# A change to a kernel

A Trainium2 kernel in Tile for eight cores. Each change is traced through the code before it is run; then its result is given, and at the end why.

## The inputs

From the reference program:

~~~python
kernel_name = 'mk_decoder_postln_d1_seqx_r8_4095b5'
~~~

The reference program's inputs, by name, type and shape, before any split over the cores:

~~~text
x: bfloat16 [64, 128, 128]
ctx_1024: bfloat16 [64, 120, 128]
L0_attn_Wq: bfloat16 [128, 128]
L0_attn_bq: bfloat16 [128]
L0_attn_Wk: bfloat16 [128, 128]
L0_attn_bk: bfloat16 [128]
L0_attn_Wv: bfloat16 [128, 128]
L0_attn_bv: bfloat16 [128]
L0_attn_Wo: bfloat16 [128, 128]
L0_attn_bo: bfloat16 [128]
L0_xattn_ln_m_g: bfloat16 [128]
L0_xattn_ln_m_b: bfloat16 [128]
L0_xattn_ln_l_g: bfloat16 [128]
L0_xattn_ln_l_b: bfloat16 [128]
L0_xattn_Wq: bfloat16 [128, 1024]
L0_xattn_Wkv: bfloat16 [128, 2048]
L0_xattn_Wout: bfloat16 [1024, 128]
L0_ffn_gate_w: bfloat16 [8, 128]
L0_ffn_w_gate: bfloat16 [8, 128, 176]
L0_ffn_w_up: bfloat16 [8, 128, 176]
L0_ffn_w_down: bfloat16 [8, 176, 128]
L0_ffn_sw_gate: bfloat16 [128, 352]
L0_ffn_sw_up: bfloat16 [128, 352]
L0_ffn_sw_down: bfloat16 [352, 128]
~~~

## The kernel

This version passes the check below. Parts that the changes do not touch are left out, as marked.

~~~python
from contextlib import nullcontext
from concourse import mybir
NB = 8
NP = NB // 2
H = 16
EPS = 1e-5
FP = mybir.dt.float32
BF = mybir.dt.bfloat16
HF = mybir.dt.float16
I32 = mybir.dt.int32
ACTF = mybir.ActivationFunctionType
ALU = mybir.AluOpType
AX = mybir.AxisListType
DEN_LO = 1e-30
DEN_HI = 1e20
def input_shard_spec():
    c = ("core_a", "core_b", "hbm")
    return {"x": (c, None, None), "ctx_1024": (c, None, None)}
def kernel(tc, ins, outs):
    nc = tc.nc
    out = outs[0]
    with (
# ... lines 23 to 26 left out
    ):
        def ps_s(name):
            return PS.tile([128, 1024], FP, name=name, tag="S")
        def ps_m(name, dt=FP):
            return PS.tile([128, 512 if dt == FP else 1024], dt, name=name, tag="mm")
        def ps_a(name, dt=FP):
            return PS.tile([128, 512 if dt == FP else 1024], dt, name=name, tag="av")
        ident = W.tile([128, 128], BF, name="ident")
        identh = W.tile([128, 128], HF, name="identh")
# ... lines 36 to 39 left out
        x_sb = P.tile([128, NB, 128], BF, name="x_sb")
        wqkvo = W.tile([128, 4, 128], BF, name="wqkvo")
        bias_in = W.tile([128, 8], BF, name="bias_in")
        bo_row = W.tile([1, 128], BF, name="bo_row")
        ctx_sb = P.tile([128, NB, 128], BF, name="ctx_sb")
        xr = ins["x"][:].rearrange("b t d -> t b d")
        cr = ins["ctx_1024"][:].rearrange("b t d -> t b d")
        nc.scalar.preload_act_table(ACTF.Softplus)
        def load_bias(eng, i, n):
            eng.dma_start(out=bias_in[:, i:i + 1], in_=ins[n][:].rearrange("(p o) -> p o", o=1))
        nc.sync.dma_start(out=x_sb[:, 0:4, :], in_=xr[:, 0:4, :])
# ... lines 51 to 55 left out
        wq_n = W.tile([128, 1024], BF, name="wq_n")
        wkv_n = W.tile([128, 2048], BF, name="wkv_n")
# ... lines 58 to 60 left out
        wout = W.tile([128, 8, 128], BF, name="wout")
        nc.sync.dma_start(out=wout[:], in_=ins["L0_xattn_Wout"][:].rearrange("(k p) d -> p k d", p=128))
        gw_n = W.tile([8, 128], BF, name="gw_n")
        nc.sync.dma_start(out=gw_n[:], in_=ins["L0_ffn_gate_w"][:, :])
        wg = W.tile([128, 1760], BF, name="wg")
        wu = W.tile([128, 1760], BF, name="wu")
        wd = W.tile([128, 14, 128], BF, name="wd")
# ... lines 68 to 78 left out
        hm = W.tile([128, 16], FP, name="hm")
# ... lines 80 to 84 left out
        m4 = W.tile([128, 4], FP, name="m4")
        nc.vector.tensor_reduce(out=m4[:], in_=hm[:].rearrange("p (g j) -> p j g", j=4), axis=AX.X, op=ALU.add)
        causal = W.tile([128, 128], BF, name="causal")
# ... lines 88 to 90 left out
        mask64 = W.tile([128, 64], BF, name="mask64")
        nc.vector.tensor_copy(out=mask64[0:64, :], in_=causal[0:64, 0:64])
        nc.vector.tensor_copy(out=mask64[64:128, :], in_=causal[64:128, 64:128])
        vs = P.tile([128, NB, H, 9], BF, name="vs")
        nc.gpsimd.memset(vs[:, :, :, 8:9], 1.0)
        for i, n in ((2, "L0_attn_bv"),):
            load_bias(nc.gpsimd, i, n)
# ... lines 98 to 100 left out
        ones_row = W.tile([1, 128], BF, name="ones_row")
        nc.vector.memset(ones_row[:], 1.0)
        ones_col = W.tile([128, 1], FP, name="ones_col")
        nc.vector.memset(ones_col[:], 1.0)
        nhalf = W.tile([128, 16], FP, name="nhalf")
        nc.vector.memset(nhalf[:], -0.5)
        eps1 = W.tile([128, 1], FP, name="eps1")
        nc.vector.memset(eps1[:], EPS)
        eps2 = W.tile([128, 1], FP, name="eps2")
        nc.vector.memset(eps2[:], EPS * EPS)
        esel = W.tile([8, 128], BF, name="esel")
# ... lines 112 to 116 left out
        def transpose(o, i, n=128):
            nc.tensor.transpose(o, i, (identh if i.dtype == HF else ident)[0:n, 0:n])
        wT = W.tile([128, 4, 128], BF, name="wT")
# ... lines 120 to 124 left out
        xT = P.tile([128, NB, 128], BF, name="xT")
        qsp = P.tile([128, NB * 128], BF, name="qsp")
        ksp = P.tile([128, NB * 128], BF, name="ksp")
        qexp = P.tile([128, 4, NB * 128], BF, name="qexp")
        ktok = P.tile([64, NB, 128], BF, name="ktok")
        def project(g):
            gs = slice(g * 4, (g + 1) * 4)
            xT_ps = ps_a("xT_ps", BF)
            for b in range(4):
                transpose(xT_ps[:, b * 128:(b + 1) * 128], x_sb[:, g * 4 + b, :])
            xTg = xT[:, gs, :].rearrange("p b t -> p (b t)")
            nc.vector.tensor_copy(out=xTg, in_=xT_ps[:, 0:512])
            cols = slice(g * 512, (g + 1) * 512)
            for i, dst in ((0, qsp), (1, ksp)):
                pp = ps_m("pp")
                nc.tensor.matmul(pp[:], lhsT=wT[:, i, :], rhs=xTg, start=True, stop=True)
                nc.scalar.activation(out=dst[:, cols], in_=pp[:], func=ACTF.Softplus, bias=bias_in[:, i:i + 1])
        def expand(p):
            c2 = slice(p * 256, (p + 1) * 256)
            for j in range(4):
                nc.vector.tensor_scalar(out=qexp[:, j, c2], in0=qsp[:, c2], scalar1=m4[:, j:j + 1], scalar2=None, op0=ALU.mult)
        def project_v(g):
            gs = slice(g * 4, (g + 1) * 4)
            vp = ps_m("vp")
            for b in range(4):
                nc.tensor.matmul(vp[:, b * 128:(b + 1) * 128], lhsT=xT[:, g * 4 + b, :], rhs=wT[:, 2, :], start=True, stop=True)
            nc.scalar.copy(out=vs[:, gs, :, 0:8], in_=vp[:].rearrange("p (b h e) -> p b h e", b=4, h=H))
            kt_ps = ps_a("kt_ps", BF)
            for b in range(4):
                transpose(kt_ps[0:64, b * 128:(b + 1) * 128], ksp[:, (g * 4 + b) * 128:(g * 4 + b) * 128 + 64])
            nc.scalar.copy(out=ktok[:, gs, :].rearrange("p b t -> p (b t)"), in_=kt_ps[0:64, 0:512])
        def bn(y, st, mv, b, rows=128):
            nc.vector.bn_stats(out=st[0:rows, b, :], in_=y)
            nc.vector.bn_aggr(out=mv[0:rows, b, :], in_=st[0:rows, b, :])
        def stat_tiles(name, n):
            return (R.tile([128, n, 6], FP, name=name + "_st", tag=name + "_st"),
                    R.tile([128, n, 2], FP, name=name + "_mv", tag=name + "_mv"))
        preload = []
        def rstd_act(mv, n, mul, add, name, rows=128):
            t = R.tile([128, n], FP, name=name + "_t", tag=name + "_t")
            r = R.tile([128, n], FP, name=name, tag=name)
            with tc.issue_after(preload[0]) if preload else nullcontext():
                nc.scalar.activation(out=t[0:rows, :], in_=mv[0:rows, :, 1], func=ACTF.Ln, scale=mul, bias=add[0:rows, :])
            nc.scalar.activation(out=r[0:rows, :], in_=t[0:rows, :], func=ACTF.Exp, scale=-0.5)
            return r
        def rstd_pow(mv, n, name):
            t = R.tile([128, n], FP, name=name + "_t", tag=name + "_t")
            r = R.tile([128, n], FP, name=name, tag=name)
            nc.gpsimd.tensor_scalar(out=t[:], in0=mv[:, :, 1], scalar1=EPS, scalar2=None, op0=ALU.add)
            nc.gpsimd.tensor_tensor(out=r[:], in0=t[:], in1=nhalf[:, 0:n], op=ALU.pow)
            return r
        def normalise(eng, o, y, mv, r, b, rows=128):
            eng.tensor_scalar(out=o, in0=y, scalar1=mv[0:rows, b, 0:1], scalar2=r[0:rows, b:b + 1], op0=ALU.subtract, op1=ALU.mult)
        kvT = P.tile([128, NB, 256], HF, name="kvT")
        nc.gpsimd.memset(kvT[:, :, 248:256], 0.0)
        x1 = P.tile([128, NB, 128], FP, name="x1")
        def self_attention(p):
            b0 = 2 * p
            pm = R.tile([128, 4, 2, 4, 64], BF, name="pm", tag="pm")
            for hh in range(2):
                s_ps = ps_s("s_ps")
                for r in range(2):
                    rg = hh * 2 + r
                    rows = slice(32 * rg, 32 * rg + 32)
                    for b in range(2):
                        for c in range(2):
                            t0 = (b0 + b) * 128 + c * 64
                            nc.tensor.matmul(
                                s_ps[64 * c:64 * c + 64, r * 512 + b * 256: r * 512 + (b + 1) * 256],
                                lhsT=ksp[rows, t0:t0 + 64], rhs=qexp[rows, :, t0:t0 + 64],
                                start=True, stop=True, tile_position=(32 * rg, 64 * c))
                nc.vector.tensor_tensor(
                    out=pm[:, hh * 2:hh * 2 + 2, :, :, :].rearrange("p r b j s -> p (r b j) s"),
                    in0=s_ps[:].rearrange("p (x s) -> p x s", s=64),
                    in1=mask64[:].unsqueeze(1).to_broadcast([128, 16, 64]), op=ALU.mult)
                yield
            kv_ps = ps_m("kv_ps")
            kvm = R.tile([128, 2, H, 9], BF, name="kvm", tag="kvm")
            for b in range(2):
                nc.tensor.matmul(kv_ps[:, b * 144:(b + 1) * 144], lhsT=ktok[:, b0 + b, :],
                                 rhs=vs[0:64, b0 + b, :, :].rearrange("p h e -> p (h e)"), start=True, stop=True)
# ... lines 206 to 211 left out
            for b in range(2):
# ... lines 213 to 215 left out
                for h in range(H):
                    for c in range(2):
                        rows = slice(64 * c, 64 * c + 64)
                        nc.tensor.matmul(o_ps[rows, b * 144 + h * 9:b * 144 + (h + 1) * 9],
                                         lhsT=pm[rows, h // 4, b, h % 4, :], rhs=vs[rows, b0 + b, h, :],
                                         start=(c == 0), stop=True, tile_position=(64 * c, 64 * c), skip_group_check=True)
                if b == 0:
                    yield
            ov = o_ps[:, 0:288].rearrange("p (x e) -> p x e", e=9)
            rd = R.tile([128, 2 * H], FP, name="rd", tag="rd")
            nc.vector.reciprocal(out=rd[:], in_=ov[:, :, 8])
            oa = R.tile([128, 2, 128], BF, name="oa", tag="oa")
# ... lines 228 to 233 left out
            oT = R.tile([128, 256], BF, name="oT", tag="oT")
# ... lines 235 to 237 left out
            for b in range(2):
                nc.tensor.matmul(a_ps[:, b * 128:(b + 1) * 128], lhsT=ones_row[:], rhs=bo_row[:], start=True, stop=False)
                nc.tensor.matmul(a_ps[:, b * 128:(b + 1) * 128], lhsT=oT[:, b * 128:(b + 1) * 128], rhs=wT[:, 3, :], start=False, stop=True)
            y1 = R.tile([128, 2, 128], FP, name="y1", tag="y1")
            nc.vector.tensor_tensor(out=y1[:], in0=a_ps[:, 0:256].rearrange("p (b d) -> p b d", b=2), in1=x_sb[:, b0:b0 + 2, :], op=ALU.add)
            st, mv = stat_tiles("a", 2)
            for b in range(2):
                bn(y1[:, b, :], st, mv, b)
            yield
            r12 = rstd_act(mv, 2, 1.0 + EPS, eps2, "r12")
            r1 = rstd_act(mv, 2, 1.0, eps1, "r1")
            xl = R.tile([128, 2, 128], HF, name="xl", tag="xl")
            for b in range(2):
                normalise(nc.vector, xl[:, b, :], y1[:, b, :], mv, r12, b)
            for b in range(2):
                normalise(nc.gpsimd, x1[:, b0 + b, :], y1[:, b, :], mv, r1, b)
            yield
            lT_ps = ps_m("lT_ps", HF)
            for b in range(2):
                transpose(lT_ps[:, b * 128:(b + 1) * 128], xl[:, b, :])
            nc.vector.tensor_scalar(
                out=kvT[:, b0:b0 + 2, 0:128], in0=lT_ps[:, 0:256].rearrange("p (b t) -> p b t", b=2),
                scalar1=bias_in[:, 5:6], scalar2=bias_in[:, 6:7], op0=ALU.mult, op1=ALU.add)
            yield
        wqT = W.tile([128, 8, 128], BF, name="wqT")
        wkT = W.tile([128, 8, 128], BF, name="wkT")
        mqk = W.tile([128, H, 128], HF, name="mqk")
        def merge_transposes(dst, src):
            t_ps = ps_m("t_ps", BF)
            for k in range(8):
                transpose(t_ps[:, k * 128:(k + 1) * 128], src[:, k * 128:(k + 1) * 128])
            nc.scalar.copy(out=dst[:].rearrange("p a b -> p (a b)"), in_=t_ps[:])
        def merge(q, dst):
            m_ps = ps_s("m_ps")
            for k in range(4):
                for o in range(2):
                    rows = slice(64 * o, 64 * o + 64)
                    nc.tensor.matmul(m_ps[:, o * 512 + k * 128: o * 512 + (k + 1) * 128],
                                     lhsT=wqT[rows, q * 4 + k, :], rhs=wkT[rows, q * 4 + k, :], start=True, stop=True)
            nc.scalar.copy(
                out=dst[:, q * 8:(q + 1) * 8, :].rearrange("p (k o) j -> p o k j", o=2),
                in_=m_ps[:].rearrange("p (o k j) -> p o k j", o=2, k=4))
        cn = P.tile([128, NB, 128], HF, name="cn")
        cst = P.tile([128, NB, 6], FP, name="cst")
        cmv = P.tile([128, NB, 2], FP, name="cmv")
        def context_norm(g, eng):
            for b in range(4 * g, 4 * g + 4):
                bn(ctx_sb[0:120, b, :], cst, cmv, b, 120)
            crs = rstd_act(cmv[:, 4 * g:4 * g + 4, :], 4, 1.0, eps1, "crs", 120)
            for b in range(4):
                normalise(eng, cn[0:120, 4 * g + b, :], ctx_sb[0:120, 4 * g + b, :], cmv[:, 4 * g:4 * g + 4, :], crs, b, 120)
        def context_transpose(g):
            cT_ps = ps_a("cT_ps", HF)
            for b in range(4):
                transpose(cT_ps[:, b * 128:b * 128 + 120], cn[0:120, g * 4 + b, :], 120)
            nc.vector.tensor_scalar(
                out=kvT[:, g * 4:(g + 1) * 4, 128:248],
                in0=cT_ps[:, 0:512].rearrange("p (b t) -> p b t", b=4)[:, :, 0:120],
                scalar1=bias_in[:, 3:4], scalar2=bias_in[:, 4:5], op0=ALU.mult, op1=ALU.add)
        NV = 3
        vbs = [P.tile([128, 2, H, 65], BF, name=f"vb{i}") for i in range(NV)]
        for v in vbs:
            nc.gpsimd.memset(v[:, :, :, 64:65], 1.0)
        rden = P.tile([128, NB, H], FP, name="rden")
        x2b = P.tile([128, NB, 128], HF, name="x2b")
        x2T = P.tile([128, NB * 128], HF, name="x2T")
        v2 = P.tile([128, NB], FP, name="v2")
        gwT = W.tile([128, 8], BF, name="gwT")
        qps = {}
        obs = {}
        y2s = {}
        def q_unit(p, j, m=mqk, dt=HF):
            if j == 0:
                qps[p] = R.tile([128, H, 2, 128], dt, name="qp", tag="qp")
            q_ps = ps_m("q_ps")
            for i in range(2):
                nc.tensor.matmul(q_ps[:, i * 256:(i + 1) * 256], lhsT=m[:, 2 * j + i, :], rhs=kvT[:, 2 * p:2 * p + 2, 0:128], start=True, stop=True)
            nc.vector.tensor_copy(out=qps[p][:, 2 * j:2 * j + 2, :, :].rearrange("p h b t -> p (h b t)"), in_=q_ps[:])
        def v_unit(bb, kt, hf):
            rows = 120 if kt else 128
            v_ps = ps_m("v_ps")
            nc.tensor.matmul(v_ps[0:rows, :], lhsT=kvT[:, bb, kt * 128:kt * 128 + rows],
                             rhs=wkv_n[:, 1024 + hf * 512: 1024 + (hf + 1) * 512], start=True, stop=True)
            nc.scalar.copy(out=vbs[bb % NV][0:rows, kt, hf * 8:(hf + 1) * 8, 0:64],
                           in_=v_ps[0:rows, :].rearrange("p (h e) -> p h e", h=8))
        def av_part(bb, hg, pT, o):
            vb = vbs[bb % NV]
            av = ps_a("av_ps")
            for h in range(4):
                for kt, rows in ((0, 128), (1, 120)):
                    nc.tensor.matmul(av[:, h * 65:(h + 1) * 65], lhsT=pT[0:rows, kt, h, :], rhs=vb[0:rows, kt, hg * 4 + h, :],
                                     start=(kt == 0), stop=(kt == 1))
            avv = av[:, 0:260].rearrange("p (h e) -> p h e", h=4)
            rd2 = rden[:, bb, hg * 4:(hg + 1) * 4]
            nc.vector.reciprocal(out=rd2, in_=avv[:, :, 64])
            nc.vector.tensor_tensor(out=o[:, hg * 4:(hg + 1) * 4, :], in0=avv[:, :, 0:64],
                                    in1=rd2.unsqueeze(2).to_broadcast([128, 4, 64]), op=ALU.mult)
        def hg_unit(bb, hg):
            p, b = bb // 2, bb % 2
            if hg == 0:
                obs[bb] = R.tile([128, H, 64], HF, name="o", tag="o")
            s_ps = ps_s("s2_ps")
            for kt in range(2):
                nc.tensor.matmul(s_ps[:, kt * 512:(kt + 1) * 512], lhsT=kvT[:, bb, kt * 128:(kt + 1) * 128],
                                 rhs=qps[p][:, hg * 4:(hg + 1) * 4, b, :], start=True, stop=True)
            pT = R.tile([128, 2, 4, 128], BF, name="pT", tag="pT", bufs=3)
            nc.scalar.activation(out=pT[:].rearrange("p k h q -> p (k h q)"), in_=s_ps[:], func=ACTF.Exp, scale=0.125)
            av_part(bb, hg, pT, obs[bb])
        def hg_slow(bb, hg):
            p, b = bb // 2, bb % 2
            if hg == 0:
                obs[bb] = R.tile([128, H, 64], BF, name="o_s", tag="o")
            s_ps = ps_s("ss_ps")
            sv = s_ps[:].rearrange("p (h k) -> p h k", h=4)
            for h in range(4):
                nc.tensor.matmul(sv[:, h, 0:248], lhsT=qps[p][:, hg * 4 + h, b, :], rhs=kvT[:, bb, 0:248], start=True, stop=True)
            mx = R.tile([128, 4], FP, name="mx_s", tag="mx_s")
            nc.vector.tensor_reduce(out=mx[:], in_=sv[:, :, 0:248], axis=AX.X, op=ALU.max)
            nc.vector.tensor_scalar(out=mx[:], in0=mx[:], scalar1=-0.125, scalar2=None, op0=ALU.mult)
            pr = R.tile([128, 4, 256], BF, name="pr_s", tag="pr_s")
            pt_ps = ps_m("pt_ps", BF)
            ptv = pt_ps[:].rearrange("p (k h q) -> p k h q", k=2, h=4)
            for h in range(4):
                nc.scalar.activation(out=pr[:, h, 0:248], in_=sv[:, h, 0:248], func=ACTF.Exp, scale=0.125, bias=mx[:, h:h + 1])
                for kt, rows in ((0, 128), (1, 120)):
                    transpose(ptv[0:rows, kt, h, :], pr[:, h, kt * 128:kt * 128 + rows])
            pT = R.tile([128, 2, 4, 128], BF, name="pT_s", tag="pT", bufs=3)
            for kt, rows in ((0, 128), (1, 120)):
                nc.vector.tensor_copy(out=pT[0:rows, kt, :, :], in_=ptv[0:rows, kt, :, :])
            av_part(bb, hg, pT, obs[bb])
        def finish(bb):
            p, b = bb // 2, bb % 2
            o = obs[bb]
            dt = o[:].dtype
            oT2_ps = ps_a("oT2_ps", dt)
            of = o[:].rearrange("p h e -> p (h e)")
            for k in range(8):
                transpose(oT2_ps[:, k * 128:(k + 1) * 128], of[:, k * 128:(k + 1) * 128])
            oT2 = R.tile([128, 8, 128], dt, name="oT2", tag="oT2")
            nc.vector.tensor_copy(out=oT2[:].rearrange("p k q -> p (k q)"), in_=oT2_ps[:])
            w_ps = ps_a("w_ps")
            for k in range(8):
                nc.tensor.matmul(w_ps[:, 0:128], lhsT=oT2[:, k, :], rhs=wout[:, k, :], start=(k == 0), stop=(k == 7))
            if b == 0:
                y2s[p] = (R.tile([128, 2, 128], FP, name="y2", tag="y2"),) + stat_tiles("b", 2)
            y2, st, mv = y2s[p]
            nc.vector.tensor_tensor(out=y2[:, b, :], in0=w_ps[:, 0:128], in1=x1[:, bb, :], op=ALU.add)
            bn(y2[:, b, :], st, mv, b)
        def norm2(p, pool_pow):
            y2, st, mv = y2s[p]
            r2 = rstd_pow(mv, 2, "r2p") if pool_pow else rstd_act(mv, 2, 1.0, eps1, "r2")
            nc.gpsimd.tensor_copy(out=v2[:, 2 * p:2 * p + 2], in_=r2[:])
            for b in range(2):
                normalise(nc.vector, x2b[:, 2 * p + b, :], y2[:, b, :], mv, r2, b)
            yield
            x2T_ps = ps_a("x2T_ps", HF)
            for b in range(2):
                transpose(x2T_ps[:, b * 128:(b + 1) * 128], x2b[:, 2 * p + b, :])
            nc.vector.tensor_copy(out=x2T[:, p * 256:(p + 1) * 256], in_=x2T_ps[:, 0:256])
            yield
        cbs = [P.tile([128, 512], BF, name=f"cb{g}") for g in range(2)]
        def router(g):
            l_ps = ps_a("l_ps")
            for b in range(4):
                nc.tensor.matmul(l_ps[:, b * 8:(b + 1) * 8], lhsT=x2T[:, (g * 4 + b) * 128:(g * 4 + b + 1) * 128], rhs=gwT[:], start=True, stop=True)
            lv = l_ps[:, 0:32].rearrange("p (b e) -> p b e", b=4)
            mx = R.tile([128, 4], FP, name="mx", tag="mx")
            nc.vector.tensor_reduce(out=mx[:], in_=lv, axis=AX.X, op=ALU.max)
            le = R.tile([128, 4, 8], FP, name="le", tag="le")
            nc.vector.tensor_tensor(out=le[:], in0=lv, in1=mx[:].unsqueeze(2).to_broadcast([128, 4, 8]), op=ALU.subtract)
            nc.scalar.activation(out=le[:], in_=le[:], func=ACTF.Exp)
            yield
            z = R.tile([128, 4], FP, name="z", tag="z")
            nc.vector.tensor_reduce(out=z[:], in_=le[:], axis=AX.X, op=ALU.add)
            nc.vector.reciprocal(out=z[:], in_=z[:])
            nc.vector.tensor_tensor(out=le[:], in0=le[:], in1=z[:].unsqueeze(2).to_broadcast([128, 4, 8]), op=ALU.mult)
            t8 = R.tile([128, 4, 8], FP, name="t8", tag="t8")
            for b in range(4):
                nc.vector.max(out=t8[:, b, :], in_=le[:, b, :])
            yield
            mk = R.tile([128, 4, 8], FP, name="mk", tag="mk")
            nc.vector.tensor_tensor(out=mk[:], in0=le[:], in1=t8[:, :, 1:2].to_broadcast([128, 4, 8]), op=ALU.is_ge)
            nc.vector.tensor_tensor(out=mk[:], in0=mk[:], in1=le[:], op=ALU.mult)
            z2 = R.tile([128, 4], FP, name="z2", tag="z2")
            nc.vector.tensor_tensor(out=z2[:], in0=t8[:, :, 0], in1=t8[:, :, 1], op=ALU.add)
            nc.vector.tensor_scalar(out=z2[:], in0=z2[:], scalar1=1e-20, scalar2=None, op0=ALU.add)
            nc.vector.reciprocal(out=z2[:], in_=z2[:])
            nc.vector.tensor_scalar(out=z2[:], in0=z2[:], scalar1=2.5, scalar2=None, op0=ALU.mult)
            cw = R.tile([128, 4, 8], BF, name="cw", tag="cw")
            nc.vector.tensor_tensor(out=cw[:], in0=mk[:], in1=z2[:].unsqueeze(2).to_broadcast([128, 4, 8]), op=ALU.mult)
            yield
            cT_ps2 = ps_a("cT_ps2", BF)
            for b in range(4):
                transpose(cT_ps2[0:8, b * 128:(b + 1) * 128], cw[:, b, :])
            cT = R.tile([8, 512], BF, name="cT", tag="cT")
            nc.vector.tensor_copy(out=cT[:], in_=cT_ps2[0:8, 0:512])
            yield
            cb_ps = ps_a("cb_ps")
            nc.tensor.matmul(cb_ps[:], lhsT=esel[:], rhs=cT[:], start=True, stop=True)
            nc.vector.tensor_copy(out=cbs[g][:], in_=cb_ps[:])
            yield
        outv = out[:].rearrange("b t d -> (b t d)").rearrange("(r q p f) -> q p r f", r=8, q=NP, p=128)
        pieces = [(128, 2), (96, 1)] + [(128, 2)] * 5 + [(128, 1)]
        hTs = {}
        mines = [P.tile([128, 256], BF, name=f"mine{p}") for p in range(NP)]
        def wcol(w, blk, m):
            if blk < 3:
                return w[:, blk * 128: blk * 128 + m]
            return w[:, 352:1760].rearrange("d (p j) -> d j p", j=11)[:, blk - 3, :]
        def ffn_up(g):
            cols = slice(g * 512, (g + 1) * 512)
            hT = R.tile([128, 14, 512], BF, name="hT", tag="hT")
            hTs[g] = hT
            blk = 0
            for m, n in pieces:
                g_ps = ps_s("g_ps")
                for k in range(n):
                    nc.tensor.matmul(g_ps[0:m, k * 512:(k + 1) * 512], lhsT=wcol(wg, blk + k, m), rhs=x2T[:, cols], start=True, stop=True)
                sg = R.tile([128, 2, 512], BF, name="sg", tag="sg", bufs=4)
                nc.scalar.activation(out=sg[0:m, 0:n, :].rearrange("p k t -> p (k t)"), in_=g_ps[0:m, 0:n * 512], func=ACTF.Silu)
                if blk >= 3:
                    eng = nc.gpsimd if blk in (3, 7, 11) else nc.vector
                    eng.tensor_tensor(out=sg[0:m, 0:n, :], in0=sg[0:m, 0:n, :], in1=cbs[g][:].unsqueeze(1).to_broadcast([128, n, 512]), op=ALU.mult)
                for k in range(n):
                    u_ps = ps_m("u_ps") if k == 0 else ps_a("u_ps2")
                    nc.tensor.matmul(u_ps[0:m, :], lhsT=wcol(wu, blk + k, m), rhs=x2T[:, cols], start=True, stop=True)
                    nc.vector.tensor_tensor(out=hT[0:m, blk + k, :], in0=u_ps[0:m, :], in1=sg[0:m, k, :], op=ALU.mult)
                blk += n
                yield
        def ffn_down(p):
            g, c0 = p // 2, (p % 2) * 256
            f_ps = ps_a("f_ps")
            st, mv = stat_tiles("f", 2)
            for j in range(2):
                o = f_ps[:, j * 128:(j + 1) * 128]
                tok = x2T[:, p * 256:(p + 1) * 256].rearrange("d (t j) -> d j t", j=2)[:, j, :]
                nc.tensor.matmul(o, lhsT=tok, rhs=identh[:], start=True, stop=False)
                for k in range(14):
                    rows = 96 if k == 2 else 128
                    nc.tensor.matmul(o, lhsT=hTs[g][0:rows, k, c0:c0 + 256].rearrange("f (t j) -> f j t", j=2)[:, j, :], rhs=wd[0:rows, k, :],
                                     start=False, stop=(k == 13))
            for j in range(2):
                bn(f_ps[:, j * 128:(j + 1) * 128], st, mv, j)
            r3 = rstd_pow(mv, 2, "r3")
            for j in range(2):
                normalise(nc.vector, mines[p][:, j * 128:(j + 1) * 128], f_ps[:, j * 128:(j + 1) * 128], mv, r3, j)
        def send(p):
            ev = P.tile([128, 8, 256], BF, name=f"ev{p}")
            with tc.collective(replica_groups=[list(range(8))], shared_outs=[ev[:]], sems=1) as cc:
                (recv,) = cc.sems
                cc.remote_dma_broadcast_einops(ev[:], mines[p][:], remote_sem=recv, repeat="R p f -> S p R f")
                cc.wait_inc(recv, 16, acquire=[ev[:]])
            for i in range(2):
                eng = nc.sync if i == 0 else nc.scalar
                eng.dma_start(out=outv[p, :, 4 * i:4 * i + 4, :], in_=ev[:, 4 * i:4 * i + 4, :])
        def run(*gens):
            gens = list(gens)
            while gens:
                for gen in list(gens):
                    try:
                        next(gen)
                    except StopIteration:
                        gens.remove(gen)
        def step(gen):
            return lambda: next(gen, None)
        AS = 9
        project(0)
        expand(0)
        a0 = self_attention(0)
        a1 = self_attention(1)
        next(a0)
        next(a0)
        project_v(0)
        expand(1)
        next(a0)
        next(a0)
        project(1)
        next(a0)
        preload.append(tc.keep_in_program_order(nc.scalar.preload_act_table_set("natural_log_exp_and_others")).ins)
        merge_transposes(wqT, wq_n)
        next(a0)
        merge_transposes(wkT, wkv_n)
        next(a0)
        merge(0, mqk)
        merge(1, mqk)
        context_norm(0, nc.gpsimd)
        next(a0)
        next(a1)
        next(a0)
        next(a1)
        context_transpose(0)
        for j in range(8):
            q_unit(0, j)
            if j < 4:
                v_unit(0, j // 2, j % 2)
            next(a1, None)
        gw_ps = ps_m("gw_ps", BF)
        nc.tensor.transpose(gw_ps[:, 0:8], gw_n[:], ident[0:8, 0:8])
        nc.vector.tensor_copy(out=gwT[:], in_=gw_ps[:, 0:8])
        a2, a3 = self_attention(2), self_attention(3)
        n20, n21 = norm2(0, False), norm2(1, False)
        n22, n23 = norm2(2, False), norm2(3, True)
        rt0, rt1 = router(0), router(1)
        side = {bb: [] for bb in range(8)}
        side[0] = [lambda: project_v(1), lambda: expand(2)] + [step(a2)] * 4 + [lambda: context_norm(1, nc.gpsimd)]
        side[1] = [(lambda j=j: q_unit(1, j)) for j in range(8)]
        side[2] = [step(n20)] * 2 + [step(a2)] * 6 + [lambda: context_transpose(1), lambda: expand(3)]
        side[3] = [(lambda j=j: q_unit(2, j)) for j in range(8)] + [step(a3)] * 3
        side[4] = [step(n21)] * 2 + [step(a3)] * 7 + [step(rt0)] * 2
        side[5] = [(lambda j=j: q_unit(3, j)) for j in range(8)] + [step(rt0)] * 4
        side[6] = [step(n22)] * 3
        for bb in range(8):
            s = side[bb]
            if bb < 7:
                vq = [(lambda k=k, bb=bb: v_unit(bb + 1, k // 2, k % 2)) for k in range(4)]
            else:
                vq = []
            for hg in range(4):
                hg_unit(bb, hg)
                if hg == 0 and bb:
                    finish(bb - 1)
                if hg < len(vq):
                    vq[hg]()
                for f in s[len(s) * hg // 4: len(s) * (hg + 1) // 4]:
                    f()
        finish(7)
        def tail():
            yield from n22
            yield from n23
            yield from check()
            yield from rt1
        cnt = R.tile([128, 1], FP, name="cnt", tag="cnt")
        okd = R.tile([128, NB * H], FP, name="okd", tag="okd")
        rall = rden[:].rearrange("p b h -> p (b h)")
        def check():
            ok1 = R.tile([128, NB * H], FP, name="ok1", tag="ok1")
            nc.vector.tensor_scalar(out=ok1[:], in0=rall, scalar1=DEN_LO, scalar2=None, op0=ALU.is_ge)
            nc.vector.tensor_scalar(out=okd[:], in0=rall, scalar1=DEN_HI, scalar2=None, op0=ALU.is_le)
            nc.vector.tensor_tensor(out=okd[:], in0=okd[:], in1=ok1[:], op=ALU.mult)
            yield
            okv = R.tile([128, NB], FP, name="okv", tag="okv")
            nc.vector.tensor_scalar(out=okv[:], in0=v2[:], scalar1=1e-18, scalar2=None, op0=ALU.is_ge)
            nc.vector.tensor_tensor(out=okd[:, 0:NB], in0=okd[:, 0:NB], in1=okv[:], op=ALU.mult)
            nc.vector.tensor_reduce(out=cnt[:], in_=okd[:], axis=AX.X, op=ALU.add)
            yield
            c_ps = ps_a("c_ps")
            nc.tensor.matmul(c_ps[0:1, 0:1], lhsT=cnt[:], rhs=ones_col[:], start=True, stop=True)
            flag = R.tile([1, 1], I32, name="flag", tag="flag")
            nc.vector.tensor_copy(out=flag[:], in_=c_ps[0:1, 0:1])
            flags.append(flag)
            yield
        flags = []
        run(ffn_up(0), tail())
# ... lines 591 to 593 left out
        with tc.If(n_ok < 128 * NB * H):
            preload.clear()
            mb = R.tile([128, H, 128], BF, name="mb", tag="mb", bufs=1)
            for q in range(2):
                merge(q, mb)
            for p in range(NP):
                for j in range(8):
                    q_unit(p, j, mb, BF)
                for b in range(2):
                    for k in range(4):
                        v_unit(2 * p + b, k // 2, k % 2)
                    for hg in range(4):
                        hg_slow(2 * p + b, hg)
                    finish(2 * p + b)
                run(norm2(p, False))
# ... lines 609 to 621 left out
~~~

## The check

Each version is built for the chip and then run in the instruction-level simulator with its race detector on. The run must end, and the outputs must be finite and agree with the reference within bounds. A version can fail by a data race, a semaphore race, a deadlock, NaN or inf, wrong values, a read of memory that it has not written, or a refusal by the build. The simulator fills memory that was never written with NaN and refuses most reads of bytes that still belong to an earlier tile. Tile gives a tile its slot at its first write; tiles of one tag take their slots in the order in which the code first writes them, while other ready work may be reordered; a deadlock over slots is found when the kernel is built.

## Change 1, to the kernel above

~~~diff
--- before.py
+++ after.py
@@ -91,6 +91,9 @@
         mask64 = W.tile([128, 64], BF, name="mask64")
         nc.vector.tensor_copy(out=mask64[0:64, :], in_=causal[0:64, 0:64])
         nc.vector.tensor_copy(out=mask64[64:128, :], in_=causal[64:128, 64:128])
+        negmask = W.tile([128, 8, 64], BF, name="negmask")
+        nc.vector.tensor_scalar(out=negmask[:], in0=mask64[:].unsqueeze(1).to_broadcast([128, 8, 64]), scalar1=3e38, scalar2=-3e38,
+                                op0=ALU.mult, op1=ALU.add)
         vs = P.tile([128, NB, H, 9], BF, name="vs")
         nc.gpsimd.memset(vs[:, :, :, 8:9], 1.0)
         for i, n in ((2, "L0_attn_bv"),):
@@ -182,27 +185,33 @@
             b0 = 2 * p
             pm = R.tile([128, 4, 2, 4, 64], BF, name="pm", tag="pm")
             for hh in range(2):
+                on_act = hh == 1
                 s_ps = ps_s("s_ps")
                 for r in range(2):
                     rg = hh * 2 + r
                     rows = slice(32 * rg, 32 * rg + 32)
+                    if on_act:
+                        nc.tensor.matmul(s_ps[:, r * 512:(r + 1) * 512], lhsT=ident[:], rhs=negmask[:].rearrange("p a s -> p (a s)"), start=True, stop=False,
+                                         skip_group_check=True)
                     for b in range(2):
                         for c in range(2):
                             t0 = (b0 + b) * 128 + c * 64
                             nc.tensor.matmul(
                                 s_ps[64 * c:64 * c + 64, r * 512 + b * 256: r * 512 + (b + 1) * 256],
                                 lhsT=ksp[rows, t0:t0 + 64], rhs=qexp[rows, :, t0:t0 + 64],
-                                start=True, stop=True, tile_position=(32 * rg, 64 * c))
-                nc.vector.tensor_tensor(
-                    out=pm[:, hh * 2:hh * 2 + 2, :, :, :].rearrange("p r b j s -> p (r b j) s"),
-                    in0=s_ps[:].rearrange("p (x s) -> p x s", s=64),
-                    in1=mask64[:].unsqueeze(1).to_broadcast([128, 16, 64]), op=ALU.mult)
-                yield
-            kv_ps = ps_m("kv_ps")
+                                start=not on_act, stop=True, tile_position=(32 * rg, 64 * c), skip_group_check=on_act)
+                pmv = pm[:, hh * 2:hh * 2 + 2, :, :, :].rearrange("p r b j s -> p (r b j) s")
+                if on_act:
+                    nc.scalar.activation(out=pmv, in_=s_ps[:].rearrange("p (x s) -> p x s", s=64), func=ACTF.Relu)
+                else:
+                    nc.vector.tensor_tensor(out=pmv, in0=s_ps[:].rearrange("p (x s) -> p x s", s=64),
+                                            in1=mask64[:].unsqueeze(1).to_broadcast([128, 16, 64]), op=ALU.mult)
+                    kv_ps = ps_m("kv_ps")
+                    for b in range(2):
+                        nc.tensor.matmul(kv_ps[:, b * 144:(b + 1) * 144], lhsT=ktok[:, b0 + b, :],
+                                         rhs=vs[0:64, b0 + b, :, :].rearrange("p h e -> p (h e)"), start=True, stop=True)
+                yield
             kvm = R.tile([128, 2, H, 9], BF, name="kvm", tag="kvm")
-            for b in range(2):
-                nc.tensor.matmul(kv_ps[:, b * 144:(b + 1) * 144], lhsT=ktok[:, b0 + b, :],
-                                 rhs=vs[0:64, b0 + b, :, :].rearrange("p h e -> p (h e)"), start=True, stop=True)
             for b in range(2):
                 nc.vector.tensor_tensor(
                     out=kvm[:, b, :, :], in0=kv_ps[:, b * 144:(b + 1) * 144].rearrange("p (h e) -> p h e", h=H),
@@ -219,8 +228,7 @@
                         nc.tensor.matmul(o_ps[rows, b * 144 + h * 9:b * 144 + (h + 1) * 9],
                                          lhsT=pm[rows, h // 4, b, h % 4, :], rhs=vs[rows, b0 + b, h, :],
                                          start=(c == 0), stop=True, tile_position=(64 * c, 64 * c), skip_group_check=True)
-                if b == 0:
-                    yield
+            yield
             ov = o_ps[:, 0:288].rearrange("p (x e) -> p x e", e=9)
             rd = R.tile([128, 2 * H], FP, name="rd", tag="rd")
             nc.vector.reciprocal(out=rd[:], in_=ov[:, :, 8])
@@ -238,27 +246,30 @@
             for b in range(2):
                 nc.tensor.matmul(a_ps[:, b * 128:(b + 1) * 128], lhsT=ones_row[:], rhs=bo_row[:], start=True, stop=False)
                 nc.tensor.matmul(a_ps[:, b * 128:(b + 1) * 128], lhsT=oT[:, b * 128:(b + 1) * 128], rhs=wT[:, 3, :], start=False, stop=True)
+            yield
             y1 = R.tile([128, 2, 128], FP, name="y1", tag="y1")
             nc.vector.tensor_tensor(out=y1[:], in0=a_ps[:, 0:256].rearrange("p (b d) -> p b d", b=2), in1=x_sb[:, b0:b0 + 2, :], op=ALU.add)
             st, mv = stat_tiles("a", 2)
             for b in range(2):
-                bn(y1[:, b, :], st, mv, b)
-            yield
+                nc.vector.bn_stats(out=st[:, b, :], in_=y1[:, b, :])
+            for b in range(2):
+                nc.vector.bn_aggr(out=mv[:, b, :], in_=st[:, b, :])
             r12 = rstd_act(mv, 2, 1.0 + EPS, eps2, "r12")
+            yield
+            xl = R.tile([128, 2, 128], HF, name="xl", tag="xl")
+            for b in range(2):
+                normalise(nc.vector, xl[:, b, :], y1[:, b, :], mv, r12, b)
             r1 = rstd_act(mv, 2, 1.0, eps1, "r1")
-            xl = R.tile([128, 2, 128], HF, name="xl", tag="xl")
-            for b in range(2):
-                normalise(nc.vector, xl[:, b, :], y1[:, b, :], mv, r12, b)
             for b in range(2):
                 normalise(nc.gpsimd, x1[:, b0 + b, :], y1[:, b, :], mv, r1, b)
             yield
             lT_ps = ps_m("lT_ps", HF)
             for b in range(2):
                 transpose(lT_ps[:, b * 128:(b + 1) * 128], xl[:, b, :])
+            yield
             nc.vector.tensor_scalar(
                 out=kvT[:, b0:b0 + 2, 0:128], in0=lT_ps[:, 0:256].rearrange("p (b t) -> p b t", b=2),
                 scalar1=bias_in[:, 5:6], scalar2=bias_in[:, 6:7], op0=ALU.mult, op1=ALU.add)
-            yield
         wqT = W.tile([128, 8, 128], BF, name="wqT")
         wkT = W.tile([128, 8, 128], BF, name="wkT")
         mqk = W.tile([128, H, 128], HF, name="mqk")
@@ -280,9 +291,10 @@
         cn = P.tile([128, NB, 128], HF, name="cn")
         cst = P.tile([128, NB, 6], FP, name="cst")
         cmv = P.tile([128, NB, 2], FP, name="cmv")
-        def context_norm(g, eng):
+        def context_stats(g):
             for b in range(4 * g, 4 * g + 4):
                 bn(ctx_sb[0:120, b, :], cst, cmv, b, 120)
+        def context_norm(g, eng):
             crs = rstd_act(cmv[:, 4 * g:4 * g + 4, :], 4, 1.0, eps1, "crs", 120)
             for b in range(4):
                 normalise(eng, cn[0:120, 4 * g + b, :], ctx_sb[0:120, 4 * g + b, :], cmv[:, 4 * g:4 * g + 4, :], crs, b, 120)
@@ -312,12 +324,15 @@
             q_ps = ps_m("q_ps")
             for i in range(2):
                 nc.tensor.matmul(q_ps[:, i * 256:(i + 1) * 256], lhsT=m[:, 2 * j + i, :], rhs=kvT[:, 2 * p:2 * p + 2, 0:128], start=True, stop=True)
+            yield
             nc.vector.tensor_copy(out=qps[p][:, 2 * j:2 * j + 2, :, :].rearrange("p h b t -> p (h b t)"), in_=q_ps[:])
-        def v_unit(bb, kt, hf):
+        def v_unit(bb, k):
+            kt, hf = k // 2, k % 2
             rows = 120 if kt else 128
             v_ps = ps_m("v_ps")
             nc.tensor.matmul(v_ps[0:rows, :], lhsT=kvT[:, bb, kt * 128:kt * 128 + rows],
                              rhs=wkv_n[:, 1024 + hf * 512: 1024 + (hf + 1) * 512], start=True, stop=True)
+            yield
             nc.scalar.copy(out=vbs[bb % NV][0:rows, kt, hf * 8:(hf + 1) * 8, 0:64],
                            in_=v_ps[0:rows, :].rearrange("p (h e) -> p h e", h=8))
         def av_part(bb, hg, pT, o):
@@ -332,7 +347,9 @@
             nc.vector.reciprocal(out=rd2, in_=avv[:, :, 64])
             nc.vector.tensor_tensor(out=o[:, hg * 4:(hg + 1) * 4, :], in0=avv[:, :, 0:64],
                                     in1=rd2.unsqueeze(2).to_broadcast([128, 4, 64]), op=ALU.mult)
-        def hg_unit(bb, hg):
+        pts = {}
+        def score(n):
+            bb, hg = n // 4, n % 4
             p, b = bb // 2, bb % 2
             if hg == 0:
                 obs[bb] = R.tile([128, H, 64], HF, name="o", tag="o")
@@ -340,9 +357,8 @@
             for kt in range(2):
                 nc.tensor.matmul(s_ps[:, kt * 512:(kt + 1) * 512], lhsT=kvT[:, bb, kt * 128:(kt + 1) * 128],
                                  rhs=qps[p][:, hg * 4:(hg + 1) * 4, b, :], start=True, stop=True)
-            pT = R.tile([128, 2, 4, 128], BF, name="pT", tag="pT", bufs=3)
-            nc.scalar.activation(out=pT[:].rearrange("p k h q -> p (k h q)"), in_=s_ps[:], func=ACTF.Exp, scale=0.125)
-            av_part(bb, hg, pT, obs[bb])
+            pts[n] = R.tile([128, 2, 4, 128], BF, name="pT", tag="pT", bufs=3)
+            nc.scalar.activation(out=pts[n][:].rearrange("p k h q -> p (k h q)"), in_=s_ps[:], func=ACTF.Exp, scale=0.125)
         def hg_slow(bb, hg):
             p, b = bb // 2, bb % 2
             if hg == 0:
@@ -365,6 +381,7 @@
             for kt, rows in ((0, 128), (1, 120)):
                 nc.vector.tensor_copy(out=pT[0:rows, kt, :, :], in_=ptv[0:rows, kt, :, :])
             av_part(bb, hg, pT, obs[bb])
+        slow = []
         def finish(bb):
             p, b = bb // 2, bb % 2
             o = obs[bb]
@@ -373,16 +390,22 @@
             of = o[:].rearrange("p h e -> p (h e)")
             for k in range(8):
                 transpose(oT2_ps[:, k * 128:(k + 1) * 128], of[:, k * 128:(k + 1) * 128])
+            yield
             oT2 = R.tile([128, 8, 128], dt, name="oT2", tag="oT2")
             nc.vector.tensor_copy(out=oT2[:].rearrange("p k q -> p (k q)"), in_=oT2_ps[:])
+            yield
             w_ps = ps_a("w_ps")
             for k in range(8):
                 nc.tensor.matmul(w_ps[:, 0:128], lhsT=oT2[:, k, :], rhs=wout[:, k, :], start=(k == 0), stop=(k == 7))
+            yield
             if b == 0:
                 y2s[p] = (R.tile([128, 2, 128], FP, name="y2", tag="y2"),) + stat_tiles("b", 2)
             y2, st, mv = y2s[p]
             nc.vector.tensor_tensor(out=y2[:, b, :], in0=w_ps[:, 0:128], in1=x1[:, bb, :], op=ALU.add)
             bn(y2[:, b, :], st, mv, b)
+            if b == 1:
+                yield
+                yield from norm2(p, not slow and p == NP - 1)
         def norm2(p, pool_pow):
             y2, st, mv = y2s[p]
             r2 = rstd_pow(mv, 2, "r2p") if pool_pow else rstd_act(mv, 2, 1.0, eps1, "r2")
@@ -393,6 +416,7 @@
             x2T_ps = ps_a("x2T_ps", HF)
             for b in range(2):
                 transpose(x2T_ps[:, b * 128:(b + 1) * 128], x2b[:, 2 * p + b, :])
+            yield
             nc.vector.tensor_copy(out=x2T[:, p * 256:(p + 1) * 256], in_=x2T_ps[:, 0:256])
             yield
         cbs = [P.tile([128, 512], BF, name=f"cb{g}") for g in range(2)]
@@ -448,21 +472,27 @@
             cols = slice(g * 512, (g + 1) * 512)
             hT = R.tile([128, 14, 512], BF, name="hT", tag="hT")
             hTs[g] = hT
-            blk = 0
-            for m, n in pieces:
-                g_ps = ps_s("g_ps")
-                for k in range(n):
-                    nc.tensor.matmul(g_ps[0:m, k * 512:(k + 1) * 512], lhsT=wcol(wg, blk + k, m), rhs=x2T[:, cols], start=True, stop=True)
-                sg = R.tile([128, 2, 512], BF, name="sg", tag="sg", bufs=4)
-                nc.scalar.activation(out=sg[0:m, 0:n, :].rearrange("p k t -> p (k t)"), in_=g_ps[0:m, 0:n * 512], func=ACTF.Silu)
-                if blk >= 3:
-                    eng = nc.gpsimd if blk in (3, 7, 11) else nc.vector
-                    eng.tensor_tensor(out=sg[0:m, 0:n, :], in0=sg[0:m, 0:n, :], in1=cbs[g][:].unsqueeze(1).to_broadcast([128, n, 512]), op=ALU.mult)
-                for k in range(n):
-                    u_ps = ps_m("u_ps") if k == 0 else ps_a("u_ps2")
-                    nc.tensor.matmul(u_ps[0:m, :], lhsT=wcol(wu, blk + k, m), rhs=x2T[:, cols], start=True, stop=True)
-                    nc.vector.tensor_tensor(out=hT[0:m, blk + k, :], in0=u_ps[0:m, :], in1=sg[0:m, k, :], op=ALU.mult)
-                blk += n
+            blks = [0, 2, 3, 5, 7, 9, 11, 13]
+            sgs = {}
+            for i in range(len(pieces) + 2):
+                if i < len(pieces):
+                    blk, (m, n) = blks[i], pieces[i]
+                    g_ps = ps_s("g_ps")
+                    for k in range(n):
+                        nc.tensor.matmul(g_ps[0:m, k * 512:(k + 1) * 512], lhsT=wcol(wg, blk + k, m), rhs=x2T[:, cols], start=True, stop=True)
+                    sg = R.tile([128, 2, 512], BF, name="sg", tag="sg", bufs=4)
+                    sgs[i] = sg
+                    nc.scalar.activation(out=sg[0:m, 0:n, :].rearrange("p k t -> p (k t)"), in_=g_ps[0:m, 0:n * 512], func=ACTF.Silu)
+                    if blk >= 3:
+                        eng = nc.gpsimd if blk in (3, 7, 11) else nc.vector
+                        eng.tensor_tensor(out=sg[0:m, 0:n, :], in0=sg[0:m, 0:n, :], in1=cbs[g][:].unsqueeze(1).to_broadcast([128, n, 512]), op=ALU.mult)
+                if i >= 2:
+                    blk, (m, n) = blks[i - 2], pieces[i - 2]
+                    sg = sgs[i - 2]
+                    for k in range(n):
+                        u_ps = ps_m("u_ps") if k == 0 else ps_a("u_ps2")
+                        nc.tensor.matmul(u_ps[0:m, :], lhsT=wcol(wu, blk + k, m), rhs=x2T[:, cols], start=True, stop=True)
+                        nc.vector.tensor_tensor(out=hT[0:m, blk + k, :], in0=u_ps[0:m, :], in1=sg[0:m, k, :], op=ALU.mult)
                 yield
         def ffn_down(p):
             g, c0 = p // 2, (p % 2) * 256
@@ -494,83 +524,88 @@
             gens = list(gens)
             while gens:
                 for gen in list(gens):
-                    try:
-                        next(gen)
-                    except StopIteration:
+                    if next(gen, gens) is gens:
                         gens.remove(gen)
-        def step(gen):
-            return lambda: next(gen, None)
-        AS = 9
+        def seq(*gens):
+            for gen in gens:
+                yield from gen
+        def wait(n):
+            for _ in range(n):
+                yield
+        def call(f, *args):
+            f(*args)
+            yield
+        def spaced(gen, n):
+            for _ in gen:
+                for _ in range(n):
+                    yield
+        def q_stream(p):
+            for j in range(8):
+                yield from q_unit(p, j)
+                yield
+        def v_stream(bb):
+            for k in range(4):
+                yield from v_unit(bb, k)
+                yield
+        def projections(g):
+            project(g)
+            yield
+            expand(2 * g)
+            yield
+            project_v(g)
+            yield
+            expand(2 * g + 1)
+        def gate_weights():
+            gw_ps = ps_m("gw_ps", BF)
+            nc.tensor.transpose(gw_ps[:, 0:8], gw_n[:], ident[0:8, 0:8])
+            nc.vector.tensor_copy(out=gwT[:], in_=gw_ps[:, 0:8])
+            yield
+        a0, a1, a2, a3 = (self_attention(p) for p in range(NP))
         project(0)
         expand(0)
-        a0 = self_attention(0)
-        a1 = self_attention(1)
-        next(a0)
         next(a0)
         project_v(0)
+        next(a0)
+        project(1)
+        preload.append(tc.keep_in_program_order(nc.scalar.preload_act_table_set("natural_log_exp_and_others")).ins)
         expand(1)
         next(a0)
         next(a0)
-        project(1)
-        next(a0)
-        preload.append(tc.keep_in_program_order(nc.scalar.preload_act_table_set("natural_log_exp_and_others")).ins)
-        merge_transposes(wqT, wq_n)
-        next(a0)
-        merge_transposes(wkT, wkv_n)
-        next(a0)
-        merge(0, mqk)
-        merge(1, mqk)
-        context_norm(0, nc.gpsimd)
-        next(a0)
-        next(a1)
-        next(a0)
-        next(a1)
-        context_transpose(0)
-        for j in range(8):
-            q_unit(0, j)
-            if j < 4:
-                v_unit(0, j // 2, j % 2)
-            next(a1, None)
-        gw_ps = ps_m("gw_ps", BF)
-        nc.tensor.transpose(gw_ps[:, 0:8], gw_n[:], ident[0:8, 0:8])
-        nc.vector.tensor_copy(out=gwT[:], in_=gw_ps[:, 0:8])
-        a2, a3 = self_attention(2), self_attention(3)
-        n20, n21 = norm2(0, False), norm2(1, False)
-        n22, n23 = norm2(2, False), norm2(3, True)
-        rt0, rt1 = router(0), router(1)
-        side = {bb: [] for bb in range(8)}
-        side[0] = [lambda: project_v(1), lambda: expand(2)] + [step(a2)] * 4 + [lambda: context_norm(1, nc.gpsimd)]
-        side[1] = [(lambda j=j: q_unit(1, j)) for j in range(8)]
-        side[2] = [step(n20)] * 2 + [step(a2)] * 6 + [lambda: context_transpose(1), lambda: expand(3)]
-        side[3] = [(lambda j=j: q_unit(2, j)) for j in range(8)] + [step(a3)] * 3
-        side[4] = [step(n21)] * 2 + [step(a3)] * 7 + [step(rt0)] * 2
-        side[5] = [(lambda j=j: q_unit(3, j)) for j in range(8)] + [step(rt0)] * 4
-        side[6] = [step(n22)] * 3
-        for bb in range(8):
-            s = side[bb]
-            if bb < 7:
-                vq = [(lambda k=k, bb=bb: v_unit(bb + 1, k // 2, k % 2)) for k in range(4)]
-            else:
-                vq = []
-            for hg in range(4):
-                hg_unit(bb, hg)
-                if hg == 0 and bb:
-                    finish(bb - 1)
-                if hg < len(vq):
-                    vq[hg]()
-                for f in s[len(s) * hg // 4: len(s) * (hg + 1) // 4]:
-                    f()
-        finish(7)
-        def tail():
-            yield from n22
-            yield from n23
-            yield from check()
-            yield from rt1
-        cnt = R.tile([128, 1], FP, name="cnt", tag="cnt")
-        okd = R.tile([128, NB * H], FP, name="okd", tag="okd")
-        rall = rden[:].rearrange("p b h -> p (b h)")
+        run(a0,
+            seq(call(merge_transposes, wqT, wq_n), call(merge_transposes, wkT, wkv_n), call(merge, 0, mqk), call(merge, 1, mqk)),
+            seq(call(context_stats, 0), call(context_norm, 0, nc.gpsimd), wait(2), call(context_transpose, 0)),
+            seq(wait(3), a1))
+        run(q_stream(0), v_stream(0), gate_weights())
+        def attention():
+            score(0)
+            yield
+            for n in range(4 * NB):
+                if n + 1 < 4 * NB:
+                    score(n + 1)
+                yield
+                av_part(n // 4, n % 4, pts[n], obs[n // 4])
+                if n % 4 == 3:
+                    live.append(finish(n // 4))
+                    if n // 4 == 3:
+                        live.append(seq(wait(12), router(0)))
+                yield
+        live = [
+            seq(*(seq(q_stream(p), wait(0)) for p in range(1, NP))),
+            seq(wait(1), *(v_stream(bb) for bb in range(1, NB))),
+            seq(call(project_v, 1), call(expand, 2), call(context_stats, 1), call(context_norm, 1, nc.gpsimd), a2, call(context_transpose, 1),
+                wait(1), call(expand, 3), a3),
+        ]
+        main = attention()
+        while next(main, live) is not live:
+            for gen in list(live):
+                if next(gen, live) is live:
+                    live.remove(gen)
+        rest = list(live)
+        flags = []
         def check():
+            rall = rden[:].rearrange("p b h -> p (b h)")
             ok1 = R.tile([128, NB * H], FP, name="ok1", tag="ok1")
+            okd = R.tile([128, NB * H], FP, name="okd", tag="okd")
             nc.vector.tensor_scalar(out=ok1[:], in0=rall, scalar1=DEN_LO, scalar2=None, op0=ALU.is_ge)
             nc.vector.tensor_scalar(out=okd[:], in0=rall, scalar1=DEN_HI, scalar2=None, op0=ALU.is_le)
             nc.vector.tensor_tensor(out=okd[:], in0=okd[:], in1=ok1[:], op=ALU.mult)
@@ -578,6 +613,7 @@
             okv = R.tile([128, NB], FP, name="okv", tag="okv")
             nc.vector.tensor_scalar(out=okv[:], in0=v2[:], scalar1=1e-18, scalar2=None, op0=ALU.is_ge)
             nc.vector.tensor_tensor(out=okd[:, 0:NB], in0=okd[:, 0:NB], in1=okv[:], op=ALU.mult)
+            cnt = R.tile([128, 1], FP, name="cnt", tag="cnt")
             nc.vector.tensor_reduce(out=cnt[:], in_=okd[:], axis=AX.X, op=ALU.add)
             yield
             c_ps = ps_a("c_ps")
@@ -586,26 +622,25 @@
             nc.vector.tensor_copy(out=flag[:], in_=c_ps[0:1, 0:1])
             flags.append(flag)
             yield
-        flags = []
-        run(ffn_up(0), tail())
+        run(seq(*rest, check(), router(1)), ffn_up(0))
         ffn_down(0)
         ffn_down(1)
         n_ok = nc.values_load(flags[0][0:1, 0:1], min_val=0, max_val=128 * NB * H)
         with tc.If(n_ok < 128 * NB * H):
             preload.clear()
+            slow.append(True)
             mb = R.tile([128, H, 128], BF, name="mb", tag="mb", bufs=1)
             for q in range(2):
                 merge(q, mb)
             for p in range(NP):
                 for j in range(8):
-                    q_unit(p, j, mb, BF)
+                    run(q_unit(p, j, mb, BF))
                 for b in range(2):
                     for k in range(4):
-                        v_unit(2 * p + b, k // 2, k % 2)
+                        run(v_unit(2 * p + b, k))
                     for hg in range(4):
                         hg_slow(2 * p + b, hg)
-                    finish(2 * p + b)
-                run(norm2(p, False))
+                    run(finish(2 * p + b))
             run(router(0))
             run(router(1))
             run(ffn_up(0))
~~~

### Trace

1. The hunks, in the order of the diff.
 - `negmask`: new W tile [128, 8, 64] BF, 1 KiB per partition, written by VectorE from `mask64`.
 - `self_attention`, first half: for `hh == 1` an identity matmul seeds both banks of `s_ps` (tag S) and ScalarE Relu writes `pm`. For `hh == 0` the VectorE multiply stays, and the `kv_ps` (tag mm) matmuls move in behind it.
 - `self_attention`, second half: yields move, statistics are split, and `r1` comes after `xl`.
 - `context_norm` splits off `context_stats` (`cst`, `cmv`).
 - `q_unit`, `v_unit` and `finish` become generators; `finish` chains `norm2`.
 - `hg_unit` becomes `score(n)` with `pts`, and `av_part` is called separately (tags S, pT, av).
 - `ffn_up` runs its up matmuls two pieces late (tag sg, 4 slots).
 - The driver is rewritten: `seq`, `wait`, `call`, the streams, a new opening order, `attention()` and `live`.
 - `check` allocates `okd` and `cnt` inside; the slow branch wraps units in `run` and sets `slow`.

2. `negmask` values. Where `mask64` is 1, 3e38 - 3e38 = 0; where it is 0, the result is -3e38. The bf16 and fp32 ranges both reach about 3.39e38, so the stored value is finite. `ident` has one 1 per column, so the product is -3e38 plus zeros. A score added to that is tiny in comparison and stays finite. Relu gives 0 on masked places and the positive softplus score elsewhere. The shape is 8*64 = 512 fp32, one bank. These values close.

3. Is the accumulation bit state right? The seed has `start=True` over 128 partitions and 512 columns of bank r, so it clears and sets all four quadrants. The four tile matmuls have `start=not on_act`, that is False, and cover partitions 64c to 64c+63 and columns b*256 to b*256+255. Each finds its bits set and adds once. The Trainium skill's PSUM page says a matmul without `first_mm` adds where the bit is set. For row tiles in one bank: the seed occupies all rows, the next matmul uses rows 32*rg, and the TensorE page states that MATMULs start and complete in program order. Within one bank only one `rg` appears. The PSUM page's collision warning concerns different row tiles of one tiling mode; a 128-row seed against a 32-row tile is not that case, and those matmuls need the seed's rows. Nothing found here.

4. The moved `kv_ps` matmuls. In the old code they stood after both `hh` trips, so they were emitted by the third `next(a0)`. In the new code, with `on_act = hh == 1`, trip `hh = 0` takes the `else` and emits
 `nc.tensor.matmul(kv_ps[...], lhsT=ktok[:, b0 + b, :], rhs=vs[0:64, b0 + b, :, :]...)`
 before the first `yield`. So the first `next(a0)` now reads `ktok[:, 0, :]`, `ktok[:, 1, :]`, and `vs[0:64, 0:2]`. Who has written those bytes by then?

5. The opening is run by hand:
 - `project(0)` writes `xT`, `qsp` and `ksp`; it touches neither `ktok` nor `vs`.
 - `expand(0)` writes `qexp` only.
 - `next(a0)`: p = 0, b0 = 0, hh = 0. Score matmuls go into `s_ps`, the masked multiply into `pm`, then `kv_ps` columns 0:144 with `ktok[:, 0, :]` and 144:288 with `ktok[:, 1, :]`.
 - `project_v(0)` comes only now; its `nc.scalar.copy(out=ktok[:, gs, :]...)` is the first write of `ktok`, and its copy into `vs[:, gs, :, 0:8]` the first write of the value columns.
 
 Before that, `vs` had only its ninth column set by `nc.gpsimd.memset(vs[:, :, :, 8:9], 1.0)`, and `ktok` nothing at all.

6. Could something else supply the bytes? `ktok` is allocated beside `qexp`, after the left-out blocks of the prologue, and the code from there to the first `next(a0)` is printed apart from lines inside `self_attention` past the moved matmuls (`self_attention` is partly left out; those lines are not reached before the first yield). `project`, `expand` and the prologue memsets do not name `ktok`. Could the scheduler move `project_v(0)` ahead? Dependencies follow the traced order: the later write of `ktok` is a write after a read and is held behind it. So the read cannot be made to follow the write. The operand is unwritten on every schedule, and the tile has had no first write, hence no slot, when it is read.

7. The other three generators are checked for the same fault. `a1` starts inside `run` after `wait(3)`, long after `project_v(0)`, which covers batches 0 to 3. `a2` and `a3` stand in one `seq` behind `call(project_v, 1)`. Only `a0` has the fault.

8. The remaining places, briefly.
 - `vbs`: `v_stream` takes 2 rounds per unit, 8 per batch. With `wait(1)` the last copy for batch 1 comes in round 9, and `av_part(4)` in round 11. It is in order.
 - `q_stream(1)`: its copies end in round 16, while `score(8)` is emitted in round 16 ahead of the live list and needs heads 0 to 3, written by j = 0 and 1 in rounds 2 and 4; heads 12 to 15 are needed by `score(11)` in round 22. That closes.
 - `pts`: `score(n+1)` precedes `av_part(n)`, two live `pT` tiles against `bufs=3`. `sg`: pieces i, i-1 and i-2 are live, three against `bufs=4`. Both close.
 - `context_stats` comes before `context_norm` in both uses, so `cmv` is written first.
 - `blks` equals the running sum of `pieces`: 0, 2, 3, 5, 7, 9, 11, 13.

9. Weighing. The seed and Relu path holds, and the stream timing checked holds. One fault stands: the first `next(a0)` reads `ktok`, and the eight value columns of `vs`, ahead of `project_v(0)`. It is certain on every schedule and is met at the start of the kernel, before any downstream number could become NaN in an output. Whether the build reports the tile without a first write or the simulator meets NaN-filled bytes, the nature is a read of memory never written. The forecast is failure by an unwritten read, with NaN as the nearest alternative label.

Verdict before the run: it reads memory that it has not written, or goes out of bounds (chance of passing: 3 in 100).

### Result

The version read memory that it had not written, or went out of bounds.

~~~text
concourse.bass_interp.WorkerFailure: Worker process crashed during simulation: 1 (exit code 1), 2 (exit code 1), 3 (exit code 1), 4 (exit code 1), 5 (exit code 1), 6 (exit code 1), 7 (exit code 1), 8 (exit code 1)
Worker 1 raised RuntimeError: Attempt to read data for sbuf tensor ktok_194 (id: 37) accessed memory that's uninitialized
(The other workers' errors are in this exception's `raised`, and on stderr.)
~~~

## Trying a fix

Steps 4 to 6 already found this: `ktok_194`, reported by worker 1 as uninitialized, is `ktok`, read by the first `next(a0)` before `project_v(0)` writes it. That producer must come first; moving its call also supplies `vs` and keeps the earlier `kv_ps` matmuls.

~~~diff
--- before.py
+++ after.py
@@ -564,6 +564,6 @@
         project(0)
         expand(0)
+        project_v(0)
         next(a0)
-        project_v(0)
         next(a0)
         project(1)
~~~

`project_v(0)` needs `xT`, `ksp`, `ident` and weights, and fills `ktok` and `vs` for batches 0 to 3. Thus `a0` and `a1` are covered; `a2` and `a3` follow `project_v(1)`. No tile is added. `vp` now precedes `kv_ps`, so the mm tag is less crowded in the opening. The Relu seed is still untested by the run, since the first fault came early. Passing is more likely than not. Chance of passing: 77 in 100.

The patched version passed the check.

The patch cures the fault: with `project_v(0)` traced first, `ktok` and `vs` have their writers before the first `next(a0)`, and the whole run passed in the simulator (not on a chip). All of change 1's matmul placement stays. What goes is the tracing of `a0`'s first score matmuls ahead of `project_v(0)`, which those matmuls did not need. The Relu seed and the interleaving passed with it, but no run tested either alone.

## Why change 1 failed

The rule comes from the order of the code: a matmul operand such as `ktok` needs its write earlier in the traced program, because Tile orders a later write behind the read and cannot turn the pair round. Before the change, the `kv_ps` matmuls stood after both `hh` trips, so the third `next(a0)` emitted them, after `project_v(0)`. A chip (not run) would multiply leftover SBUF bytes into `kv_ps`, which feeds `kvm`.

The trace in hindsight. The forecast was right, by the right cause. Step 5 decided it by running the opening by hand, and step 6 closed the escape through rescheduling. The result settles step 9's open question: the build finished, and the simulator refused the read rather than carrying NaN on to an output. The seed with Relu in steps 2 and 3 and the stream order in step 8 stand in the patched version, which supports them in the simulator only. Step 6 named the left-out lines of `self_attention` and did not rest on them.

To carry over. When a consumer is moved to an earlier segment of a generator, list which calls the driver makes before that `next`, and check that the bytes each operand reads are written in those calls, here `project_v(0)` for `ktok` and the value columns of `vs`, or earlier in the prologue or in the generator itself.
